# A change to a kernel

A Trainium2 kernel in raw Bass. Each change is traced through the code before it is run; then its result is given, and at the end why.

## The inputs

From the reference program:

~~~python
kernel_name = 'mk_prb_d2_jaxref_r8_2c4117'
~~~

The reference program's inputs, by name, type and shape:

~~~text
L0_attn_x: float32 [2, 1024, 128]
L0_attn_in_proj_w: float32 [512, 128]
L0_attn_conv_w: float32 [256, 1, 4]
L0_attn_conv_b: float32 [256]
L0_attn_A_log: float32 [256, 64]
L0_attn_B_w: float32 [64, 256]
L0_attn_C_w: float32 [64, 256]
L0_attn_D_param: float32 [256]
L0_attn_dt_w: float32 [256, 256]
L0_attn_dt_b: float32 [256]
L0_attn_out_proj_w: float32 [128, 256]
L0_attn_norm_w: float32 [128]
L0_ffn_router_gate: float32 [8, 128]
L0_ffn_w_gate: float32 [8, 512, 128]
L0_ffn_router_up: float32 [8, 128]
L0_ffn_w_up: float32 [8, 512, 128]
L0_ffn_router_down: float32 [8, 512]
L0_ffn_w_down: float32 [8, 128, 512]
L1_attn_Wq: float32 [16, 128, 64]
L1_attn_Wk: float32 [16, 128, 64]
L1_attn_Wv: float32 [16, 128, 64]
L1_attn_Wo: float32 [1024, 128]
L1_attn_gamma: float32 [128]
L1_attn_beta: float32 [128]
L1_ffn_w_up: float32 [512, 128]
L1_ffn_w_down: float32 [128, 512]
~~~

## The kernel

This version passes the check below. Parts that the changes do not touch are left out, as marked.

~~~python
import numpy as np
import concourse.bass as bass
from concourse import mybir
from collections import namedtuple
from contextlib import ExitStack
FP32 = mybir.dt.float32
BF16 = mybir.dt.bfloat16
FP32R = mybir.dt.float32r
U32 = mybir.dt.uint32
ALU = mybir.AluOpType
ACT = mybir.ActivationFunctionType
AX = mybir.AxisListType
P = 128
B, S, D = 2, 1024, 128
T = B * S
NT = T // P
BLK = 512
INNER, STATE, KW = 256, 64, 4
DH = INNER // P
E, FF = 8, 512
KC = FF // P
H, HS = 16, 64
HP = H // 2
QT = S // P
EPS_LN, EPS_RMS, EPS_LN2, EPS_T = 1e-5, 1e-6, 1e-3, 1e-8
UN = 16
UNITS = STATE // UN
PER = BLK // P
NB = T // BLK
NEG = -1.0e30
V_NORM, V_CB, V_DTB, V_D = 0, 1, 1 + DH, 1 + 2 * DH
V_CW = 1 + 3 * DH
V_A = V_CW + DH * KW
VECS = V_A + DH * STATE
class Memory:
    pass
def prepare(nc, d, m, ps):
    with ExitStack() as ctx:
        sb = lambda n, s, t=FP32: ctx.enter_context(nc.sbuf_tensor(n, s, t))
        sem = lambda n: ctx.enter_context(nc.semaphore(n))
        X = sb("X", [P, NT, D])
        XR = sb("XR", [P, NT, D])
        xrT = m.dt[:, 0, :]
        XP = m.u_mem[:, :].rearrange("p (a s) -> p a s", s=KW - 1 + S)
# ... lines 45 to 123 left out
        def _(pool):
            nc.gpsimd.memset(XP[:, :, 0:KW - 1], 0.0).then_inc(consts, 1)
            nc.gpsimd.memset(m.zeros[:, :], 0.0)
            nc.gpsimd.memset(m.PT[:, UNITS * B * 2, :], 0.0)
            pool.wait_ge(ln_done, NT)
            nc.gpsimd.tensor_tensor(m.acc[:, :, :], X[:, :, :], xn[:, :, :], ALU.add).then_inc(lg, 1)
            pool.wait_ge(xc_done, 4)
            pool.wait_ge(dt_done, 1)
            nc.gpsimd.tensor_tensor(m.u[:, 1, 0:S], m.dt[:, 1, 0:S], xc[:, 1, 0:S], ALU.mult)
            pool.wait_ge(dt_done, 2)
            nc.gpsimd.tensor_tensor(m.u[:, 1, S:T], m.dt[:, 1, S:T], xc[:, 1, S:T], ALU.mult)
# ... lines 135 to 157 left out
            def silu_xc(b):
                for c in range(DH):
                    i = b * DH + c
                    act.wait_ge(cv_ready, i + 1)
                    nc.scalar.activation(xc[:, c, b * S:(b + 1) * S], cv[i], ACT.Silu).then_inc(xc_done, 1)
            def high_parts(b):
                for blk in (2 * b, 2 * b + 1):
                    act.wait_ge(mm_bc, blk + 1)
                    nc.scalar.copy(bc_p[0][:, blk * BLK:(blk + 1) * BLK], ps[blk % 2][:, :]).then_inc(bc_hi, 1)
            def absolutes(b):
                for i in range(4 * b, 4 * b + 4):
                    act.wait_ge(mm_dt, i + 1)
                    nc.scalar.activation(tile_of(m.dt, i), ps[dt_bank[i]][:, :], ACT.Abs, bias=dt_b[:, i % 2:i % 2 + 1]).then_inc(sp_abs, 1)
# ... lines 171 to 189 left out
        def _(dve):
            cnt = [0]
            def link(ins):
                cnt[0] += 1
                ins.then_inc(v, 1)
                dve.wait_ge(v, cnt[0])
# ... lines 196 to 203 left out
            link(ins)
            link(nc.vector.tensor_scalar(rr[:, 0, :], mv[:, :, 1], EPS_LN, None, ALU.add))
            link(nc.vector.reciprocal(rr[:, 1, :], rr[:, 0, :]))
            link(nc.vector.tensor_tensor(rr[:, 1, :], rr[:, 1, :], mv[:, :, 1], ALU.mult))
            nc.vector.tensor_scalar(rr[:, 1, :], rr[:, 1, :], EPS_RMS, None, ALU.add).then_inc(rr_in, 1)
            dve.wait_ge(rr_sqrt, 1)
            link(nc.vector.reciprocal(rr[:, :, :], rr[:, :, :]))
            dve.sem_inc(rr_done, 1)
            for t in range(NT):
                nc.vector.tensor_scalar(xn[:, t, :], X[:, t, :], mv[:, t, 0:1], rstd[:, t:t + 1], ALU.subtract, ALU.mult).then_inc(ln_done, 1)
            dve.wait_ge(ld_s, 16)
            nc.vector.tensor_copy(m.Dp[:, :], vec[:, V_D:V_D + DH])
            for q in range(4):
                dve.wait_ge(xn_T, 2 * q + 2)
                nc.vector.tensor_scalar(xrT[:, q * BLK:(q + 1) * BLK], ps[5 + 2 * (q % 2)][:, :], norm_w[:, 0:1], None, ALU.mult).then_inc(xr_out, 1)
            dve.wait_ge(ld_w, 80)
            dve.wait_ge(consts, 1)
# ... lines 221 to 234 left out
            def split(blk):
                c0 = slice(blk * BLK, (blk + 1) * BLK)
                dve.wait_ge(bc_hi, blk + 1)
                link(nc.vector.tensor_tensor(res[:, blk % 2, :], ps[blk % 2][:, :], bc_p[0][:, c0], ALU.subtract))
                link(nc.vector.tensor_copy(bc_p[1][:, c0], res[:, blk % 2, :]))
                nc.vector.tensor_tensor(bc_p[2][:, c0], res[:, blk % 2, :], bc_p[1][:, c0], ALU.subtract).then_inc(bc_done, 1)
            def relu(i):
                b = i // 4
                dve.wait_ge(sp_abs, i + 1)
                if i % 4 == 0:
                    dve.wait_ge(xc_done, 3 + b)
                nc.vector.tensor_scalar(rl[b][:, i % 2, (i // 2 % 2) * BLK:(i // 2 % 2 + 1) * BLK], ps[dt_bank[i]][:, :],
                                        dt_b[:, i % 2:i % 2 + 1], 0.0, ALU.add, ALU.max).then_inc(sp_relu, 1)
# ... lines 248 to 265 left out
            dve.wait_ge(rt_exp, 1)
            link(nc.vector.tensor_scalar(pr[:, :, 0], dif[:, :], 1.0, None, ALU.add))
            link(nc.vector.reciprocal(pr[:, :, 0], pr[:, :, 0]))
            link(nc.vector.tensor_tensor(pr[:, :, 1], pr[:, :, 0], dif[:, :], ALU.mult))
# ... lines 270 to 307 left out
            def product(bank, w, blk):
                for k in range(DH):
                    ins = nc.tensor.matmul(ps[bank][:, :], lhsT=w(k), rhs=xc[:, k, blk * BLK:(blk + 1) * BLK], start=(k == 0), stop=(k == DH - 1))
                return ins
# ... lines 312 to 329 left out
class GateProjectNorm:
    def __init__(self, nc, m, ps, ctx, yg):
        sb = lambda n, s, t=FP32: ctx.enter_context(nc.sbuf_tensor(n, s, t))
        sem = lambda n: ctx.enter_context(nc.semaphore(n))
        self.nc, self.m, self.ps, self.yg = nc, m, ps, yg
        self.st6, self.mv, self.r1 = sb("n_st6", [P, NT, 6]), sb("n_mv", [P, NT, 2]), sb("n_r", [P, NT])
        self.y_T, self.y_dx, self.y_gated, self.y_mm, self.y_acc = [sem(n) for n in ("y_T", "y_dx", "y_gated", "y_mm", "y_acc")]
        self.n_st, self.n_in, self.n_sqrt, self.n_rec, self.n_done, self.n_mm, self.n_cp = [sem(n) for n in (
            "n_stats", "n_in", "n_sqrt", "n_rec", "n_done", "n_mm", "n_cp")]
    def tiles(self, x, k):
        return x[:, PER * k:PER * (k + 1), :].rearrange("p t h -> p (t h)")
    def y_transposes(self, pe, i):
        nc, m, ps = self.nc, self.m, self.ps
        for h in range(DH):
            if i >= 2:
                pe.wait_ge(self.y_dx, 2 * (i - 2) + h + 1)
            for t in range(PER):
                j, c = divmod(t * DH + h, 4)
                ins = nc.tensor.transpose(ps[2 * (i % 2) + h][:, t * P:(t + 1) * P], m.u[:, j, i * BLK + c * P:i * BLK + (c + 1) * P], m.ident[:, :])
            ins.then_inc(self.y_T, 1)
    def project(self, pe, k):
        nc, m, ps, yg = self.nc, self.m, self.ps, self.yg
        pe.wait_ge(self.y_gated, 2 * k + 2)
        if k >= 2:
            pe.wait_ge(self.y_acc, k - 1)
        for t in range(PER):
            for h in range(DH):
                ins = nc.tensor.matmul(ps[4 + k % 2][:, t * P:(t + 1) * P], lhsT=yg[:, k % 2, h, t * P:(t + 1) * P], rhs=m.w_oT[:, h, :],
                                       start=(h == 0), stop=(h == DH - 1))
        ins.then_inc(self.y_mm, 1)
    def norm_transposes(self, pe, k):
        nc, m, ps = self.nc, self.m, self.ps
        pe.wait_ge(self.n_done, k + 1)
        if k >= 2:
            pe.wait_ge(self.n_cp, k - 1)
        for j in range(PER):
            ins = nc.tensor.transpose(ps[6 + k % 2][:, j * P:(j + 1) * P], m.xn2[:, PER * k + j, :], m.ident[:, :])
        ins.then_inc(self.n_mm, 1)
    def gate(self, pool, k):
        for h in range(DH):
            pool.wait_ge(self.y_dx, 2 * k + h + 1)
            y = self.yg[:, k % 2, h, :]
            self.nc.gpsimd.tensor_tensor(y, y, self.m.sz_back[:, h, k * BLK:(k + 1) * BLK], ALU.mult).then_inc(self.y_gated, 1)
    def norm_copies(self, act, k):
        nc, m, ps, r1 = self.nc, self.m, self.ps, self.r1
        c = slice(PER * k, PER * (k + 1))
        act.wait_ge(self.n_in, k + 1)
        nc.scalar.activation(r1[:, c], r1[:, c], ACT.Sqrt).then_inc(self.n_sqrt, 1)
        act.wait_ge(self.n_done, k + 1)
        nc.scalar.copy(self.tiles(m.yatt, k), self.tiles(m.xn2, k))
        act.wait_ge(self.n_mm, k + 1)
        nc.scalar.copy(m.xn2T[:, k * BLK:(k + 1) * BLK], ps[6 + k % 2][:, :]).then_inc(self.n_cp, 1)
    def add_D(self, dve, i):
        nc, m, ps = self.nc, self.m, self.ps
        for h in range(DH):
            dve.wait_ge(self.y_T, 2 * i + h + 1)
            if i >= 2:
                dve.wait_ge(self.y_mm, i - 1)
            nc.vector.scalar_tensor_tensor(self.yg[:, i % 2, h, :], m.xc_back[:, h, i * BLK:(i + 1) * BLK], m.Dp[:, h:h + 1],
                                           ps[2 * (i % 2) + h][:, :], ALU.mult, ALU.add).then_inc(self.y_dx, 1)
    def norm(self, dve, k):
        nc, m, ps, st6, mv, r1 = self.nc, self.m, self.ps, self.st6, self.mv, self.r1
        c = slice(PER * k, PER * (k + 1))
        dve.wait_ge(self.y_mm, k + 1)
        nc.vector.tensor_tensor(self.tiles(m.acc, k), ps[4 + k % 2][:, :], self.tiles(m.acc, k), ALU.add).then_inc(self.y_acc, 1)
        dve.wait_ge(self.y_acc, k + 1)
        for t in range(PER * k, PER * (k + 1)):
            ins = nc.vector.bn_stats(st6[:, t, :], m.acc[:, t, :])
        ins.then_inc(self.n_st, 1)
        dve.wait_ge(self.n_st, 2 * k + 1)
        for t in range(PER * k, PER * (k + 1)):
            ins = nc.vector.bn_aggr(mv[:, t, :], st6[:, t, :])
        ins.then_inc(self.n_st, 1)
        dve.wait_ge(self.n_st, 2 * k + 2)
        nc.vector.tensor_scalar(r1[:, c], mv[:, c, 1], EPS_LN, None, ALU.add).then_inc(self.n_in, 1)
        dve.wait_ge(self.n_sqrt, k + 1)
        nc.vector.reciprocal(r1[:, c], r1[:, c]).then_inc(self.n_rec, 1)
        dve.wait_ge(self.n_rec, k + 1)
        for t in range(PER * k, PER * (k + 1)):
            ins = nc.vector.tensor_scalar(m.xn2[:, t, :], m.acc[:, t, :], mv[:, t, 0:1], r1[:, t:t + 1], ALU.subtract, ALU.mult)
        ins.then_inc(self.n_done, 1)
def scan_and_experts(nc, d, m, ps):
    with ExitStack() as ctx:
        sb = lambda n, s, t=FP32: ctx.enter_context(nc.sbuf_tensor(n, s, t))
        sem = lambda n: ctx.enter_context(nc.semaphore(n))
        RA, RD, RH, RB = 4, 4, 2, 4
        AHEAD = 4
        Bs = sb("Bs", [P, RB, BLK])
        dA = m.dA
        dBx = sb("dBx", [P, RD, DH, BLK])
        hh = dBx
        hC = sb("hC", [P, RH, DH, BLK])
        carry = sb("carry", [P, STATE, DH])
        cbb = sb("cbb", [P, 2 * E, P])
        xs = sb("xs", [P, 2 * E, P])
        act_mem = sb("gate_act", [P, 2, FF])
        sg, gg = act_mem[:, 0, :], act_mem[:, 1, :]
        eo = act_mem[:, :, :].rearrange("p a n -> p (a n)")
        inter = sb("inter", [P, FF])
        interT = sb("interT", [P, KC, P])
        Ld = sb("Ld", [P, E])
        top = sb("topd", [P, E])
        idx = sb("idxd", [P, E], U32)
        idf = sb("idfd", [P, 2])
        dif = sb("difd", [P, 1])
        edif = sb("edif", [P, 1])
        pr = sb("prd", [P, 2])
        cd = sb("cd", [P, 2, E])
        psB, psC, psY, G, U = ps[0:2], ps[2:4], ps[4:6], ps[6], ps[7]
        s_psB, s_Bs, s_dA, s_dBx, s_psC, s_scan, s_hC, s_y, s_carry = [sem(n) for n in (
            "psB_full", "Bs_full", "dA_full", "dBx_full", "psC_full", "scanned", "hC_full", "y_added", "carried")]
        s_cbb, s_xs, s_gate, s_up, s_tanh, s_gg, s_int, s_intT, s_intE, s_lg, s_lgc, s_dif, s_exp, s_dn0, s_dn1, s_cd, s_cmb, s_sum, s_out, s_q = [
            sem(n) for n in ("cbb_full", "xs_full", "gate_done", "up_done", "tanh_done", "gg_done",
                             "inter_done", "interT_mm", "interT_done", "logits_mm", "logits_out", "dif_done", "exp_done", "down0", "down1",
                             "weights_done", "weighted", "summed", "tile_out", "dve_own")]
        s_zero, s_at, s_yout, s_init = sem("carry_zero"), sem("reached"), sem("y_out"), sem("first_set")
        s_back = [sem("loaded_back0"), sem("loaded_back1")]
        OFF = 4
        ALL = B * 2 * STATE
        behind = GateProjectNorm(nc, m, ps, ctx, hC)
        block = ctx.enter_context(nc.Block())
        def loops(eng, body, start_block, end_block):
            with eng.Fori(0, B, 1) as b:
                cb = b * (2 * STATE)
                with eng.Fori(0, 2, 1) as tc:
                    ct = tc * STATE
                    start_block(cb, ct)
                    with eng.Fori(0, UNITS, 1) as ic:
                        body(cb, ct, ic * UN)
                    end_block(cb, ct)
        nothing = lambda cb, ct: None
        @block.sync
        def _(sp):
            rows = m.comb_dram.rearrange("t e n -> t (e n)")
            sp.dma_start(cbb[:, :, :].rearrange("p e n -> p (e n)"), rows[0:1, :].to_broadcast([P, 2 * E * P])).then_inc(s_cbb, 16)
            def body(cb, ct, n0):
                q = (cb + ct + n0) // UN
                sp.wait_ge(s_xs, 2 * q + 2)
                sp.dma_start(cbb[:, :, :].rearrange("p e n -> p (e n)"),
                             rows[bass.ds(q + 1, 1), :].to_broadcast([P, 2 * E * P])).then_inc(s_cbb, 16)
            loops(sp, body, nothing, nothing)
            sp.wait_ge(s_cbb, 16 * (NT + 1))
            sp.dma_start(m.wqkv[:, :, :], d.wqkv[0]).then_inc(s_cbb, 16)
            sp.wait_ge(s_cbb, 16 * (NT + 2))
        @block.scalar
        def _(act):
            act.sem_inc(s_Bs, OFF)
            act.sem_inc(s_dA, OFF)
            def copy_B(N, s):
                act.wait_ge(s_psB, N + (s + 1))
                act.wait_ge(s_dBx, N + (OFF + s - RB + 1))
                nc.scalar.copy(Bs[:, s % RB, :], psB[s % 2][:, :]).then_inc(s_Bs, 1)
            def turned(q):
                act.wait_ge(s_intT, q + 1)
                nc.scalar.copy(interT[:, :, :].rearrange("p k n -> p (k n)"), G[:, :]).then_inc(s_intE, 1)
            def exp_dif(q):
                act.wait_ge(s_dif, q + 1)
                nc.scalar.activation(edif[:, :], dif[:, :], ACT.Exp).then_inc(s_exp, 1)
            def weigh(q, half):
                if half:
                    act.wait_ge(s_cd, q + 1)
                act.wait_ge((s_dn0, s_dn1)[half], q + 1)
                for j in range(4):
                    e = 4 * half + j
                    ins = nc.scalar.mul(eo[:, e * P:(e + 1) * P], (U, G)[half][:, j * P:(j + 1) * P], cd[:, 0, e:e + 1])
                ins.then_inc(s_cmb, 1)
            def body(cb, ct, n0):
                N = cb + ct + n0
                t0 = (cb + ct) * 8
                q = N // UN
                for s in range(UN):
                    copy_B(N, s)
                    act.wait_ge(s_scan, N + (OFF + s - RA + 1))
                    nc.scalar.activation(dA[:, s % RA, 0, :], m.dt[:, 0, bass.ds(t0, BLK)], ACT.Exp, scale=m.A[:, 0, bass.ds(n0 + s, 1)])
                    nc.scalar.activation(dA[:, s % RA, 1, :], m.dt[:, 1, bass.ds(t0, BLK)], ACT.Exp, scale=m.A[:, 1, bass.ds(n0 + s, 1)]).then_inc(s_dA, 1)
                    if s == 2:
                        turned(q)
                    if s == 5:
                        exp_dif(q)
                    if s == 7:
                        weigh(q, 1)
                    if s == 8:
                        weigh(q, 0)
                    if s == 13:
                        act.wait_ge(s_gate, q + 2)
                        act.wait_ge(s_out, q + 1)
                        nc.scalar.activation(sg, G[:, :], ACT.Tanh, scale=0.5).then_inc(s_tanh, 1)
            loops(act, body, nothing, nothing)
            act.wait_ge(s_gate, NT + 1)
            act.wait_ge(s_up, NT + 1)
            for b in range(B):
                act.dma_start(m.xc_back[:, :, b * S:(b + 1) * S], m.xc_dram[:, :, b * S:(b + 1) * S]).then_inc(s_back[b], 16)
                act.dma_start(m.sz_back[:, :, b * S:(b + 1) * S], m.sz_dram[:, :, b * S:(b + 1) * S]).then_inc(s_back[b], 16)
            for s in range(AHEAD - 2):
                copy_B(B * 2 * STATE, s)
            turned(NT)
            exp_dif(NT)
            weigh(NT, 1)
            weigh(NT, 0)
            for k in range(NB):
                behind.norm_copies(act, k)
        @block.gpsimd
        def _(pool):
            nc.gpsimd.memset(inter[:, :], 0.0).then_inc(s_int, 1)
            nc.gpsimd.memset(m.accx[:, 0, :], 0.0).then_inc(s_init, 1)
            pool.wait_ge(s_init, 1)
            pool.sem_inc(s_dBx, OFF)
            def add_up(q, sq):
                pool.wait_ge(s_cmb, 2 * q + 2)
                n = E * P
                for step in range(3):
                    n //= 2
                    if step:
                        pool.wait_ge(s_sum, sq + step)
                    nc.gpsimd.tensor_tensor(eo[:, 0:n], eo[:, 0:n], eo[:, n:2 * n], ALU.add).then_inc(s_sum, 1)
                pool.wait_ge(s_sum, sq + 3)
                pool.sem_inc(s_at, 1)
                a = m.accx[:, bass.ds(q, 1), :].rearrange("p a h -> p (a h)") if not isinstance(q, int) else m.accx[:, q, :]
                nc.gpsimd.tensor_tensor(a, a, eo[:, 0:P], ALU.add).then_inc(s_out, 1)
            def body(cb, ct, n0):
                N = cb + ct + n0
                t0 = (cb + ct) * 8
                q = N // UN
                for s in range(UN):
                    pool.wait_ge(s_Bs, N + (OFF + s + 1))
                    pool.wait_ge(s_hC, N + (OFF + s - RD + 1))
                    pool.sem_inc(s_at, 1)
                    nc.gpsimd.tensor_tensor(dBx[:, s % RD, :, :], m.u[:, :, bass.ds(t0, BLK)],
                                            Bs[:, s % RB, :].unsqueeze(1).to_broadcast([P, DH, BLK]), ALU.mult).then_inc(s_dBx, 1)
                    if s in (3, 6):
                        gu = s // 6
                        pool.wait_ge(s_cbb, q * 16 + 16)
                        pool.wait_ge((s_gate, s_up)[gu], q + 1)
                        pool.sem_inc(s_at, 1)
                        nc.gpsimd.tensor_tensor(xs[:, gu * E:(gu + 1) * E, :], cbb[:, gu * E:(gu + 1) * E, :],
                                                m.xnT[:, bass.ds(N * 8, P)].unsqueeze(1).to_broadcast([P, E, P]), ALU.mult).then_inc(s_xs, 1)
                    if s == 10:
                        add_up(q, 3 * q)
            loops(pool, body, nothing, nothing)
            pool.wait_ge(s_back[0], 32)
            behind.gate(pool, 0)
            behind.gate(pool, 1)
            add_up(NT, 3 * NT)
            pool.wait_ge(s_back[1], 32)
            behind.gate(pool, 2)
            behind.gate(pool, 3)
        @block.vector
        def _(dve):
            dve.sem_inc(s_scan, OFF)
            dve.sem_inc(s_hC, OFF)
            OWN = 7
            def link(ins):
                ins.then_inc(s_q, 1)
            def router(q, step):
                own = q * OWN
                if step == 0:
                    dve.wait_ge(s_lg, q + 1)
                    nc.vector.tensor_copy(Ld[:, :], G[:, 0:E]).then_inc(s_lgc, 1)
                if step == 1:
                    dve.wait_ge(s_init, 1)
                    dve.wait_ge(s_lgc, q + 1)
                    link(nc.vector.max(top[:, :], Ld[:, :]))
                if step == 2:
                    dve.wait_ge(s_q, own + 1)
                    nc.vector.tensor_tensor(dif[:, :], top[:, 1:2], top[:, 0:1], ALU.subtract).then_inc(s_dif, 1)
                    link(nc.vector.max_index(idx[:, :], top[:, :], Ld[:, :]))
                if step == 3:
                    dve.wait_ge(s_q, own + 2)
                    link(nc.vector.tensor_copy(idf[:, :], idx[:, 0:2]))
                if step == 4:
                    dve.wait_ge(s_exp, q + 1)
                    link(nc.vector.tensor_scalar(pr[:, 0:1], edif[:, :], 1.0, None, ALU.add))
                if step == 5:
                    dve.wait_ge(s_q, own + 4)
                    link(nc.vector.reciprocal(pr[:, 0:1], pr[:, 0:1]))
                    dve.wait_ge(s_q, own + 5)
                    link(nc.vector.tensor_tensor(pr[:, 1:2], pr[:, 0:1], edif[:, :], ALU.mult))
                if step == 6:
                    nc.vector.tensor_scalar(cd[:, 0, :], m.iota8[:, :], idf[:, 0:1], pr[:, 0:1], ALU.is_equal, ALU.mult)
                    dve.wait_ge(s_q, own + 6)
                    link(nc.vector.tensor_scalar(cd[:, 1, :], m.iota8[:, :], idf[:, 1:2], pr[:, 1:2], ALU.is_equal, ALU.mult))
                if step == 7:
                    dve.wait_ge(s_q, own + 7)
                    nc.vector.tensor_tensor(cd[:, 0, :], cd[:, 0, :], cd[:, 1, :], ALU.add).then_inc(s_cd, 1)
            def times_C(N, s):
                dve.wait_ge(s_psC, N + (s + 1))
                dve.wait_ge(s_y, N + (OFF + s - RH + 1))
                nc.vector.tensor_tensor(hC[:, s % RH, :, :], hh[:, s % RD, :, :],
                                        psC[s % 2][:, :].unsqueeze(1).to_broadcast([P, DH, BLK]), ALU.mult).then_inc(s_hC, 1)
            def body(cb, ct, n0):
                N = cb + ct + n0
                q = N // UN
                for s in range(UN):
                    dve.wait_ge(s_dA, N + (OFF + s + 1))
                    dve.wait_ge(s_dBx, N + (OFF + s + 1))
                    for h in range(DH):
                        ins = nc.vector.tensor_tensor_scan(hh[:, s % RD, h, :], dA[:, s % RA, h, :], dBx[:, s % RD, h, :],
                                                           carry[:, bass.ds(n0 + s, 1), h], ALU.mult, ALU.add)
                    ins.then_inc(s_scan, 1)
                    if 2 <= s < 6:
                        router(q, 2 * s - 4)
                    if s:
                        times_C(N, s - 1)
                    if 2 <= s < 6:
                        router(q, 2 * s - 3)
                    if s == 12:
                        dve.wait_ge(s_tanh, q + 1)
                        nc.vector.scalar_tensor_tensor(gg, sg, 1.0, G[:, :], ALU.add, ALU.mult).then_inc(s_gg, 1)
                    if s == 15:
                        dve.wait_ge(s_gg, q + 1)
                        dve.wait_ge(s_up, q + 2)
                        nc.vector.scalar_tensor_tensor(inter[:, :], gg, 0.5, U[:, :], ALU.mult, ALU.mult).then_inc(s_int, 1)
                    dve.wait_ge(s_scan, N + (OFF + s + 1))
                    nc.vector.tensor_scalar(carry[:, bass.ds(n0 + s, 1), :].rearrange("p n h -> p (n h)"), hh[:, s % RD, :, BLK - 1],
                                            1.0, None, ALU.mult).then_inc(s_carry, 1)
                times_C(N, UN - 1)
            with dve.Fori(0, B, 1) as b:
                cb = b * (2 * STATE)
                nc.vector.memset(carry[:, :, :], 0.0).then_inc(s_zero, 1)
                with dve.Fori(0, 2, 1) as tc:
                    ct = tc * STATE
                    dve.wait_ge(s_zero, b + 1)
                    dve.wait_ge(s_carry, cb + ct)
                    dve.sem_inc(s_at, 1)
                    with dve.Fori(0, UNITS, 1) as ic:
                        body(cb, ct, ic * UN)
                    dve.wait_ge(s_y, cb + ct + (OFF + STATE))
                    for j in range(2):
                        ins = nc.vector.tensor_scalar(m.u[:, j, bass.ds((cb + ct) * 8, BLK)], psY[j][:, :], 1.0, None, ALU.mult)
                    ins.then_inc(s_yout, 1)
            dve.wait_ge(s_back[0], 32)
            behind.add_D(dve, 0)
            for step in range(8):
                router(NT, step)
            for i in range(1, NB + 1):
                if i == NB // B:
                    dve.wait_ge(s_back[1], 32)
                if i < NB:
                    behind.add_D(dve, i)
                if i == NB:
                    dve.wait_ge(s_out, NT + 1)
                behind.norm(dve, i - 1)
        @block.tensor
        def _(pe):
            pe.sem_inc(s_y, OFF)
            pe.sem_inc(s_gate, 1)
            pe.sem_inc(s_up, 1)
            gate = [(0, e) for e in range(E)]
            up = [(1, e) for e in range(E)]
            plan = {6: gate[0:2], 7: gate[2:4], 8: gate[4:6], 9: gate[6:8],
                    10: up[0:2], 11: up[2:4], 12: up[4:5], 13: up[5:7], 14: up[7:8]}
            down = {1: [(0, 0), (0, 1)], 2: [(0, 2), (0, 3)], 3: [(1, 0), (1, 1)], 4: [(1, 2), (1, 3)]}
            def units(q, s):
                return m.PT[0:96, bass.ds(q + s // UN, 1), :].rearrange("p a t -> p (a t)")
            def bcast_B(N, q, s):
                if s >= 2 or not isinstance(N, int):
                    pe.wait_ge(s_Bs, N + (OFF + s - 2 + 1))
                nc.tensor.matmul(psB[s % 2][:, :], lhsT=m.sel[:, 0, s % UN, :], rhs=units(q, s), start=True, stop=True).then_inc(s_psB, 1)
            def bcast_C(N, q, s):
                pe.wait_ge(s_hC, N + (OFF + s - 2 + 1))
                nc.tensor.matmul(psC[s % 2][:, :], lhsT=m.sel[:, 1, s % UN, :], rhs=units(q, s), start=True, stop=True).then_inc(s_psC, 1)
            def add_y(N, s):
                pe.wait_ge(s_hC, N + (OFF + s + 1))
                for t in range(4):
                    for h in range(DH):
                        j = t * DH + h
                        ins = nc.tensor.matmul(psY[j // 4][:, (j % 4) * P:(j % 4 + 1) * P], lhsT=hC[:, s % RH, h, t * P:(t + 1) * P],
                                               rhs=m.ident[:, :], is_transpose=True, start=False, stop=False, skip_group_check=True)
                ins.then_inc(s_y, 1)
            def inter_T(q):
                pe.wait_ge(s_int, q + 1)
                for k in range(KC):
                    ins = nc.tensor.transpose(G[:, k * P:(k + 1) * P], inter[:, k * P:(k + 1) * P], m.ident[:, :])
                ins.then_inc(s_intT, 1)
            def down_products(q, s):
                if s == 1:
                    pe.wait_ge(s_intE, q + 1)
                    for k in range(KC):
                        ins = nc.tensor.matmul(G[:, 0:E], lhsT=interT[:, k, :], rhs=m.w_rdT[:, k, :], start=(k == 0), stop=(k == KC - 1))
                    ins.then_inc(s_lg, 1)
                for half, k in down.get(s, []):
                    if half and k == 0:
                        pe.wait_ge(s_lgc, q + 1)
                    ins = nc.tensor.matmul((U, G)[half][:, :], lhsT=interT[:, k, :],
                                           rhs=m.w_dnT[:, k, 4 * half:4 * half + 4, :].rearrange("p e h -> p (e h)"),
                                           start=(k == 0), stop=(k == KC - 1))
                    if k == KC - 1:
                        ins.then_inc((s_dn0, s_dn1)[half], 1)
            def body(cb, ct, n0):
                N = cb + ct + n0
                q = N // UN
                for s in range(UN):
                    if s == 0:
                        inter_T(q)
                    down_products(q, s)
                    for gu, e in plan.get(s, []):
                        if e == 0:
                            pe.wait_ge(s_xs, 2 * q + (1 + gu))
                            pe.wait_ge(s_cmb, 2 * q + (1 + gu))
                        ins = nc.tensor.matmul((G, U)[gu][:, :], lhsT=xs[:, gu * E + e, :], rhs=m.wT[gu][:, e, :], start=(e == 0), stop=(e == E - 1))
                        if e == E - 1:
                            ins.then_inc((s_gate, s_up)[gu], 1)
                    bcast_C(N, q, s + 1)
                    if s:
                        add_y(N, s - 1)
                    bcast_B(N, q, s + AHEAD)
                add_y(N, UN - 1)
            def start_block(cb, ct):
                for j in range(2):
                    nc.tensor.matmul(psY[j][:, :], lhsT=m.zeros[:, 0:P], rhs=m.zeros[:, :], start=True, stop=False, skip_group_check=True)
            def end_block(cb, ct):
                pe.wait_ge(s_yout, (cb + ct) // STATE + 1)
            for s in range(AHEAD):
                bcast_B(0, 0, s)
            bcast_C(0, 0, 0)
            loops(pe, body, start_block, end_block)
            inter_T(NT)
            pe.wait_ge(s_Bs, ALL + OFF + AHEAD - 2)
            behind.y_transposes(pe, 0)
            down_products(NT, 1)
            down_products(NT, 2)
            behind.y_transposes(pe, 1)
            down_products(NT, 3)
            down_products(NT, 4)
            behind.project(pe, 0)
            for i in range(2, NB + 2):
                if i < NB:
                    behind.y_transposes(pe, i)
                if i <= NB:
                    behind.project(pe, i - 1)
                if i == 2:
                    pe.wait_ge(s_cmb, 2 * NT + 2)
                behind.norm_transposes(pe, i - 2)
def attention(nc, d, m, psum):
    ORDER = [7, 0, 6, 1, 5, 2, 4, 3]
    items = []
    entries = []
    for b in range(B):
        mine = [("s", b, qt, h) for qt in ORDER for h in range(2)]
        for at, w in ((3, 0), (7, 1), (11, 2)):
            mine.insert(at + w, ("p", 1 - b, w, 0))
        entries += mine
    items = [e for e in entries if e[0] == "s"]
    NE, NI, NP = len(entries), len(items), len(items) // 2
    entry_of = [i for i, e in enumerate(entries) if e[0] == "s"]
    last_w = max(i for i, e in enumerate(entries) if e[0] == "p" and e[1] == 1)
    PRO = 3
    LT, LV, LP = 2, 4, 3
    entry = lambda k: entry_of[k % NI] + (k // NI) * NE
    with ExitStack() as ctx:
        sb = lambda n, s, t=FP32: ctx.enter_context(nc.sbuf_tensor(n, s, t))
        sem = lambda n: ctx.enter_context(nc.semaphore(n))
        wqkv = m.wqkv
        wo = sb("wo", [P, HP + 1, D])
        maskb = sb("maskb", [P, P], BF16)
        qs = [[sb(f"q{b}{h}", [P, S], FP32R) for h in range(2)] for b in range(B)]
        k_hi = [[sb(f"k_hi{b}{h}", [P, S], FP32R) for h in range(2)] for b in range(B)]
        k_lo = [[sb(f"k_lo{b}{h}", [P, S], FP32R) for h in range(2)] for b in range(B)]
        x_qk = sb("x_qk", [P, 2, S])
        q_lo = sb("q_lo", [P, S], FP32R)
        own = [slice(0, HS), slice(HS, P)]
        V = sb("V", [P, B, QT, P])
        Pr = sb("Pr", [P, 4, S])
        PT = sb("PTs", [P, 4, S])
        nmax = sb("nmax", [P, 2])
        rsum = sb("rsum", [P, 8])
        rinv = sb("rinv", [P, 8])
        cst = sb("t_cst", [P, P])
        asum = sb("t_as", [P, 2])
        thrs = sb("t_thr", [P, 4])
        wts = [sb("t_tu", [P, FF]), sb("t_td", [P, FF])]
        low = sb("t_low", [P, FF])
        sqx = sb("t_sqx", [P, NT, D])
        t_ld, t_as, t_thr, t_p = sem("t_ld"), sem("t_as"), sem("t_thr"), sem("t_pool")
        GHOST = BLK + P
        O = sb("O", [P, 2, P])
        OT = sb("OT", [P, 2, P])
        slot = [psum[:, 0:2, :].rearrange("p a t -> p (a t)"), psum[:, 2:4, :].rearrange("p a t -> p (a t)")]
        pPT = psum[:, 4:6, :].rearrange("p a t -> p (a t)")
        pO, pW = psum[:, 6, :], psum[:, 7, :]
        a_ld, a_w, a_z = sem("a_ld"), sem("a_w"), sem("a_zero")
        s_hi, s_lo, s_stk, s_mask = sem("a_high"), sem("a_low"), sem("a_stacked"), sem("a_masked")
        STK = 6 * 16
        s_full, s_free, s_max, s_T, s_ev, s_PV, s_norm, s_oT, s_oTs, s_Wo, s_add = [sem("a_" + n) for n in (
            "slot_full", "slot_free", "max", "PT_mm", "PT_out", "O_mm", "O_out", "OT_mm", "OT_out", "Wo_mm", "added")]
        OFF = 8
        block = ctx.enter_context(nc.Block())
        @block.sync
        def _(sp):
            sp.dma_start(wo[:, 1:HP + 1, :], d.wo).then_inc(a_ld, 16)
            sp.dma_start(maskb[:, :], d.maskb).then_inc(a_ld, 16)
            sp.dma_start(m.tw[0][:, :], d.t_upT).then_inc(t_ld, 16)
            sp.dma_start(m.tw[1][:, :], d.t_dnT).then_inc(t_ld, 16)
            sp.dma_start(cst[:, :], d.half_mean).then_inc(t_ld, 16)
            sp.dma_start(m.gb[:, 0, :], d.gamma.to_broadcast([P, D])).then_inc(t_ld, 16)
            sp.dma_start(m.gb[:, 1, :], d.beta.to_broadcast([P, D])).then_inc(t_ld, 16)
            def stack(g, b):
                def copy(to, src, h):
                    sp.dma_start(to[own[1 - h], :].bitcast(FP32), src[own[h], :].bitcast(FP32)).then_inc(s_stk, 16)
                sp.wait_ge(s_lo, 4 * g + 2)
                for h in range(2):
                    copy(qs[b][h], q_lo, h)
                sp.wait_ge(s_hi, 2 * g + 2)
                for h in range(2):
                    copy(k_hi[b][h], k_hi[b][h], h)
                sp.wait_ge(s_lo, 4 * g + 4)
                for h in range(2):
                    copy(k_lo[b][h], k_lo[b][h], h)
            stack(0, 0)
            with sp.Fori(0, HP, 1) as hp:
                stack(2 * hp + 1, 1)
                sp.wait_ge(s_full, hp * NE + (PRO + last_w + 1))
                sp.dma_start(wqkv[:, :, :].rearrange("p a e -> p (a e)"),
                             d.wqkv.rearrange("n p a e -> n p (a e)")[bass.ds(hp + 1, 1)].rearrange("n p e -> (n p) e")).then_inc(a_w, 16)
                stack(2 * hp + 2, 0)
            sp.wait_ge(s_stk, STK * (2 * HP + 1))
        @block.gpsimd
        def _(pool):
            nc.gpsimd.memset(V[:, 1, :, :], 0.0).then_inc(a_z, 1)
            nc.gpsimd.memset(Pr[:, 4 - LT:4, 0:GHOST], 0.0).then_inc(a_z, 1)
            nc.gpsimd.memset(wo[:, 0, :], 0.0).then_inc(a_z, 1)
            nc.gpsimd.memset(rsum[:, :], 1.0).then_inc(a_z, 1)
            def low_parts(g, b):
                for n in range(4):
                    w, h = n // 2, n % 2
                    pool.wait_ge(s_lo, 4 * g + n)
                    if h == 0:
                        pool.wait_ge(s_hi, 2 * g + 1 + w)
                    if n == 0:
                        pool.wait_ge(s_stk, g * STK)
                    low, high = (q_lo, k_lo[b][h])[w], (qs, k_hi)[w][b][h]
                    nc.gpsimd.tensor_tensor(low[own[h], :], x_qk[own[h], w, :], high[own[h], :].bitcast(FP32), ALU.subtract).then_inc(s_lo, 1)
# ... lines 862 to 871 left out
            for i in range(2):
                wi, wt, thr = m.tw[i], wts[i], thrs
                nc.gpsimd.tensor_scalar(wt[:, :], wi[:, :], thr[:, i:i + 1], None, ALU.is_gt).then_inc(t_p, 1)
                pool.wait_ge(t_p, done + 1)
                nc.gpsimd.tensor_scalar(low[:, :], wi[:, :], thr[:, 2 + i:3 + i], None, ALU.is_lt).then_inc(t_p, 1)
                pool.wait_ge(t_p, done + 2)
                nc.gpsimd.tensor_tensor(wt[:, :], low[:, :], wt[:, :], ALU.subtract).then_inc(t_p, 1)
# ... lines 879 to 888 left out
        def _(pe):
            pe.sem_inc(s_T, OFF - LT)
            pe.sem_inc(s_PV, OFF - LV)
            pe.sem_inc(s_oT, OFF - LP)
            pe.sem_inc(s_Wo, OFF - LP)
            def project(base, i, e, wbase):
                _, b, w, _ = e
                pe.wait_ge(s_free, base + (OFF + i - 1))
                if wbase is not None:
                    pe.wait_ge(a_w, wbase)
                if w < 2:
# ... lines 900 to 907 left out
            def scores(base, i, e):
                _, b, qt, h = e
                n = (qt + 1) * P
                pe.wait_ge(s_free, base + (OFF + i - 1))
                for c in range(0, n, BLK):
                    w = min(BLK, n - c)
                    for part in range(2):
                        ins = nc.tensor.matmul(slot[i % 2][:, c:c + w], lhsT=qs[b][h][:, qt * P:(qt + 1) * P], rhs=(k_hi, k_lo)[part][b][h][:, c:c + w],
                                               start=(part == 0), stop=(part == 1))
                ins.then_inc(s_full, 1)
            def values(base, k):
                _, b, qt, h = items[k % NI]
                pe.wait_ge(s_ev, base + (OFF + k + 1))
                pe.wait_ge(s_norm, base + (OFF + k))
                for t in range(qt + 1):
                    ins = nc.tensor.matmul(pO[:, 0:HS], lhsT=PT[:, k % 4, t * P:(t + 1) * P], rhs=V[:, b, t, h * HS:(h + 1) * HS],
                                           start=(t == 0), stop=(t == qt))
                ins.then_inc(s_PV, 1)
            def turn(base, ebase, k):
                _, b, qt, h = items[k % NI]
                pe.wait_ge(s_free, ebase + (OFF + PRO + entry(k) + 1))
                pe.wait_ge(s_ev, base + (OFF + k))
                for t in range(qt + 1):
                    ins = nc.tensor.transpose(pPT[:, t * P:(t + 1) * P], Pr[:, k % 4, t * P:(t + 1) * P], m.ident[:, :])
                ins.then_inc(s_T, 1)
            def pair_turn(pbase, kbase, p):
                pe.wait_ge(s_norm, kbase + (OFF + 2 * p + 2))
                pe.wait_ge(s_add, pbase + (OFF + p))
                nc.tensor.transpose(pW[:, 0:P], O[:, p % 2, :], m.ident[:, :]).then_inc(s_oT, 1)
            def pair_out(pbase, p, w):
                pe.wait_ge(s_oTs, pbase + (OFF + p + 1))
                nc.tensor.matmul(pW[:, 0:D], lhsT=OT[:, p % 2, :], rhs=w, start=True, stop=True).then_inc(s_Wo, 1)
            for w in range(3):
                project(0, w, ("p", 0, w, 0), None)
            pe.wait_ge(t_as, 1)
            nc.tensor.matmul(pW[:, 0:2], lhsT=cst[:, :], rhs=asum[:, :], start=True, stop=True).then_inc(t_thr, 1)
# ... lines 944 to 946 left out
            with pe.Fori(0, HP, 1) as hp:
                kb, eb, pb = hp * NI, hp * NE, hp * NP
                wo_of = lambda p: wo[:, bass.ds(hp + (0 if p < 0 else 1), 1), :].rearrange("p a e -> p (a e)")
                k = 0
                for i, e in enumerate(entries):
                    if e[0] == "p":
                        project(eb, PRO + i, e, None if e[1] == 1 else hp * 16 + 16)
                        continue
                    if k % (NI // B) == 0:
# ... lines 956 to 975 left out
        def _(act):
            act.sem_inc(s_free, OFF)
            act.sem_inc(s_oTs, OFF - LP)
            def projected(base, kbase, i, e, k, g):
                _, b, w, _ = e
                act.wait_ge(s_full, base + (i + 1))
                if w < 2:
                    if not isinstance(g, int):
                        act.wait_ge(s_lo, 4 * g)
                    scale = (HS ** -0.5, 1.0)[w]
                    nc.scalar.mul(x_qk[:, w, :], slot[i % 2], scale).then_inc(s_free, 1)
                else:
                    if k is not None:
                        act.wait_ge(s_PV, kbase + (OFF + k))
                    nc.scalar.copy(V[:, b, :, :].rearrange("p t e -> p (t e)"), slot[i % 2]).then_inc(s_free, 1)
            def high_parts(base, i, e):
                _, b, w, _ = e
                act.wait_ge(s_free, base + (OFF + i + 1))
                for h in range(2):
                    ins = nc.scalar.copy((qs, k_hi)[w][b][h][own[h], :], x_qk[own[h], w, :])
                ins.then_inc(s_hi, 1)
            def pair_copy(pbase, p):
                act.wait_ge(s_oT, pbase + (OFF + p + 1))
                act.wait_ge(s_Wo, pbase + (OFF + p - 1))
                nc.scalar.copy(OT[:, p % 2, :], pW[:, 0:P]).then_inc(s_oTs, 1)
            for w in range(3):
                projected(0, 0, w, ("p", 0, w, 0), None, 0)
                if w < 2:
                    high_parts(0, w, ("p", 0, w, 0))
# ... lines 1005 to 1026 left out
        def _(dve):
            dve.sem_inc(s_max, OFF)
            dve.sem_inc(s_ev, OFF - LT)
            dve.sem_inc(s_norm, OFF - LV)
            dve.sem_inc(s_add, OFF - LP)
            nc.vector.memset(PT[:, :, 0:GHOST], 0.0).then_inc(a_z, 1)
            nc.vector.memset(rinv[:, :], 1.0).then_inc(a_z, 1)
# ... lines 1034 to 1042 left out
            dve.wait_ge(t_thr, 1)
            nc.vector.tensor_scalar(thrs[:, 0:2], pW[:, 0:2], 1.0, None, ALU.mult)
            nc.vector.tensor_scalar(thrs[:, 2:4], pW[:, 0:2], -1.0, None, ALU.mult).then_inc(t_thr, 1)
            dve.wait_ge(a_z, 7)
            dve.wait_ge(a_ld, 32)
            def normalise(base, pbase, k):
                _, b, qt, h = items[k % NI]
                p = k // 2
                dve.wait_ge(s_PV, base + (OFF + k + 1))
                dve.wait_ge(s_ev, base + (OFF + k + 1))
                if h == 0:
                    dve.wait_ge(s_oT, pbase + (OFF + p - 1))
                nc.vector.tensor_scalar(O[:, p % 2, h * HS:(h + 1) * HS], pO[:, 0:HS], rinv[:, k % 8:k % 8 + 1], None, ALU.mult).then_inc(s_norm, 1)
            def evacuate(base, k):
                n = (items[k % NI][2] + 1) * P
                dve.wait_ge(s_T, base + (OFF + k + 1))
                dve.wait_ge(s_PV, base + (OFF + k - 3))
                nc.vector.reciprocal(rinv[:, k % 8:k % 8 + 1], rsum[:, k % 8:k % 8 + 1])
                nc.vector.tensor_copy(PT[:, k % 4, 0:n], pPT[:, 0:n]).then_inc(s_ev, 1)
            def add(pbase, p):
                _, b, qt, _ = items[(2 * p) % NI]
                dve.wait_ge(s_Wo, pbase + (OFF + p + 1))
                y = m.yatt[:, b * QT + qt, :]
                nc.vector.tensor_tensor(y, y, pW[:, 0:D], ALU.add).then_inc(s_add, 1)
# ... lines 1067 to 1092 left out
def ternary_and_last(nc, d, m, psum):
    with ExitStack() as ctx:
        sb = lambda n, s, t=FP32: ctx.enter_context(nc.sbuf_tensor(n, s, t))
        sem = lambda n: ctx.enter_context(nc.semaphore(n))
        w = m.tw
        hh = sb("t_h", [P, 4, FF])
        hT = sb("t_hT", [P, 2, KC, P])
        sq = sb("t_sq", [P, FF])
# ... lines 1101 to 1108 left out
        LAG = 3
        block = ctx.enter_context(nc.Block())
        @block.sync
        def _(sp):
            for g in range(2):
                sp.wait_ge(f_fin, g + 1)
                c = slice(g * NT // 2, (g + 1) * NT // 2)
                sp.dma_start(m.out[:, c, :], m.acc[:, c, :]).then_inc(f_out, 16)
            sp.wait_ge(f_out, 32)
        @block.tensor
        def _(pe):
            for t in range(NT + 2):
# ... lines 1121 to 1124 left out
                if 1 <= t <= NT:
# ... lines 1126 to 1129 left out
                    for k in range(KC):
                        ins = nc.tensor.transpose(ps[2 + j % 2][:, k * P:(k + 1) * P], hh[:, j % 4, k * P:(k + 1) * P], m.ident[:, :])
                    ins.then_inc(f_hT, 1)
                if t >= 2:
# ... lines 1134 to 1141 left out
        def _(act):
            nc.scalar.activation(rx[:, :], m.ssx[:, :], ACT.Sqrt, scale=1.0 / D).then_inc(f_xs, 1)
            act.wait_ge(f_xs, 2)
            for t in range(NT + LAG):
                if t < NT:
                    act.wait_ge(f_up, t + 1)
                    if t >= 4:
                        act.wait_ge(f_hT, t - 3)
                        act.wait_ge(f_sq, t - 3)
                    nc.scalar.activation(hh[:, t % 4, :], ps[t % 2], ACT.Gelu, scale=rx[:, t:t + 1]).then_inc(f_gelu, 1)
                if t == 4:
                    act.wait_ge(l_in, 1)
# ... lines 1154 to 1161 left out
        def _(pool):
            for k, (a, b, op) in enumerate(((m.yatt, 0, ALU.mult), (m.yatt, 1, ALU.add))):
                pool.wait_ge(l_done, 1)
                if k:
                    pool.wait_ge(l_pool, k)
                nc.gpsimd.tensor_tensor(a, a, m.gb[:, b, :].unsqueeze(1).to_broadcast([P, NT, D]), op).then_inc(l_pool, 1)
            pool.wait_ge(l_pool, 2)
            nc.gpsimd.tensor_tensor(m.acc, m.acc, m.yatt, ALU.add).then_inc(l_pool, 1)
        @block.vector
        def _(dve):
            cnt = [0]
            def link(ins):
                cnt[0] += 1
                ins.then_inc(f_v, 1)
                dve.wait_ge(f_v, cnt[0])
            dve.wait_ge(f_xs, 1)
            link(nc.vector.tensor_scalar(rx[:, :], rx[:, :], EPS_T, None, ALU.add))
            nc.vector.reciprocal(rx[:, :], rx[:, :]).then_inc(f_xs, 1)
            for t in range(NT):
                ins = nc.vector.bn_stats(st6[:, t, :], m.yatt[:, t, :])
            link(ins)
            for t in range(NT):
# ... lines 1184 to 1187 left out
                if t:
                    dve.wait_ge(f_sq, t)
                nc.vector.tensor_tensor_reduce(out=sq[:, :], in0=hh[:, t % 4, :], in1=hh[:, t % 4, :], scale=1.0, scalar=0.0,
                                               op0=ALU.mult, op1=ALU.add, accum_out=ssh[:, t:t + 1]).then_inc(f_sq, 1)
                if t == 1:
                    for u in range(NT):
                        ins = nc.vector.bn_aggr(mv[:, u, :], st6[:, u, :])
                    link(ins)
                    nc.vector.tensor_scalar(r1[:, :], mv[:, :, 1], EPS_LN2, None, ALU.add).then_inc(l_in, 1)
                if t == 5:
                    dve.wait_ge(l_sqrt, 1)
# ... lines 1199 to 1204 left out
            dve.wait_ge(f_sqr, 1)
            link(nc.vector.tensor_scalar(rh[:, :], rh[:, :], EPS_T, None, ALU.add))
            link(nc.vector.reciprocal(rh[:, :], rh[:, :]))
            dve.wait_ge(l_pool, 3)
# ... lines 1209 to 1213 left out
def both_layers(nc, d, out, stage=3):
    with ExitStack() as ctx:
        sb = lambda n, s, t=FP32: ctx.enter_context(nc.sbuf_tensor(n, s, t))
        psum = ctx.enter_context(nc.psum_tensor("psum", [P, 8, BLK], FP32))
# ... lines 1218 to 1230 left out
        with ExitStack() as mamba:
            sb = lambda n, s, t=FP32: mamba.enter_context(nc.sbuf_tensor(n, s, t))
            dram = lambda n, s: nc.dram_tensor(n, s, FP32, kind="Internal").ap()
# ... lines 1234 to 1250 left out
        sb = lambda n, s, t=FP32: ctx.enter_context(nc.sbuf_tensor(n, s, t))
# ... lines 1252 to 1291 left out
INPUTS = ["x", "vec", "w_inT", "w_bcT", "w_dtT", "w_oT", "w_rT", "w_rdT", "w_gT", "w_uT", "w_dnT", "wqkv", "wo", "gamma", "beta",
          "t_upT", "t_dnT", "half_mean", "maskb", "ident", "iota8", "sel"]
def kernel(**inputs):
    import concourse.bacc as bacc
    from concourse.bass_utils import run_bass_kernel_spmd
    arrays = layout({k: np.asarray(v) for k, v in inputs.items()})
    nc = bacc.Bacc("TRN2", target_bir_lowering=False, num_devices=1)
    d = namedtuple("Inputs", INPUTS)(*[nc.dram_tensor("in_" + n, arrays[n].shape, mybir.dt.from_np(arrays[n].dtype), kind="ExternalInput").ap()
                                       for n in INPUTS])
    out = nc.dram_tensor("out", (P, NT, D), FP32, kind="ExternalOutput").ap()
    both_layers(nc, d, out)
    r = run_bass_kernel_spmd(nc, [{"in_" + n: arrays[n] for n in INPUTS}], core_ids=[0])
    return r.results[0]["out"].transpose(1, 0, 2).reshape(B, S, D)
~~~

## The check

Each version is built for the chip and then run in the instruction-level simulator with its race detector on. The run must end, and the outputs must be finite and agree with the reference within bounds. A version can fail by a data race, a semaphore race, a deadlock, NaN or inf, wrong values, a read of memory that it has not written, or a refusal by the build. The simulator fills memory that was never written with NaN and refuses most reads of bytes that still belong to an earlier tile.

## Change 1, to the kernel above

~~~diff
--- before.py
+++ after.py
@@ -534,6 +534,7 @@
             nc.gpsimd.memset(m.accx[:, 0, :], 0.0).then_inc(s_init, 1)
             pool.wait_ge(s_init, 1)
             pool.sem_inc(s_dBx, OFF)
+            pool.sem_inc(s_carry, OFF // 2)
             def add_up(q, sq):
                 pool.wait_ge(s_cmb, 2 * q + 2)
                 n = E * P
@@ -553,6 +554,7 @@
                 for s in range(UN):
                     pool.wait_ge(s_Bs, N + (OFF + s + 1))
                     pool.wait_ge(s_hC, N + (OFF + s - RD + 1))
+                    pool.wait_ge(s_carry, N // 2 + (OFF // 2 + (s - RD) // 2 + 1))
                     pool.sem_inc(s_at, 1)
                     nc.gpsimd.tensor_tensor(dBx[:, s % RD, :, :], m.u[:, :, bass.ds(t0, BLK)],
                                             Bs[:, s % RB, :].unsqueeze(1).to_broadcast([P, DH, BLK]), ALU.mult).then_inc(s_dBx, 1)
@@ -639,9 +641,11 @@
                         dve.wait_ge(s_gg, q + 1)
                         dve.wait_ge(s_up, q + 2)
                         nc.vector.scalar_tensor_tensor(inter[:, :], gg, 0.5, U[:, :], ALU.mult, ALU.mult).then_inc(s_int, 1)
-                    dve.wait_ge(s_scan, N + (OFF + s + 1))
-                    nc.vector.tensor_scalar(carry[:, bass.ds(n0 + s, 1), :].rearrange("p n h -> p (n h)"), hh[:, s % RD, :, BLK - 1],
-                                            1.0, None, ALU.mult).then_inc(s_carry, 1)
+                    if s % 2:
+                        dve.wait_ge(s_scan, N + (OFF + s + 1))
+                        r = (s - 1) % RD
+                        nc.vector.tensor_scalar(carry[:, bass.ds(n0 + s - 1, 2), :], hh[:, r:r + 2, :, BLK - 1],
+                                                1.0, None, ALU.mult).then_inc(s_carry, 1)
                 times_C(N, UN - 1)
             with dve.Fori(0, B, 1) as b:
                 cb = b * (2 * STATE)
@@ -649,7 +653,7 @@
                 with dve.Fori(0, 2, 1) as tc:
                     ct = tc * STATE
                     dve.wait_ge(s_zero, b + 1)
-                    dve.wait_ge(s_carry, cb + ct)
+                    dve.wait_ge(s_carry, (cb + ct) // 2 + OFF // 2)
                     dve.sem_inc(s_at, 1)
                     with dve.Fori(0, UNITS, 1) as ic:
                         body(cb, ct, ic * UN)
~~~

### Trace

1. Hunks in order.
 - Pool gains `pool.sem_inc(s_carry, OFF // 2)`, an offset of 2 on `s_carry`.
 - Pool's `dBx` step gains a wait on `s_carry`.
 - DVE's carry copy now runs only for odd s. It copies two states from slots r and r+1 of `hh` into two rows of `carry`. The wait on `s_scan` before it moves under `if s % 2`.
 - The block-start wait becomes `(cb + ct) // 2 + OFF // 2`.

2. Counts at block start. With cb=ct=0 the DVE wait is 2, met only by Pool's increment, since DVE has made none yet. At ct=64 it is 34: 32 pair copies plus 2. At cb=128 it is 66: 64 copies plus 2. The last block asks 98 after 96 copies. Pool's increment needs only its own memset and `s_init`, so no cycle arises here.

3. Could two incrementing engines make `s_carry` a semaphore race? DVE's first copy follows its wait for 2, so Pool's increment is ordered before every DVE increment. Pool's own waits follow its increment. The wait for 2 closes this.

4. Pool's wait is `N // 2 + (OFF // 2 + (s - RD) // 2 + 1)`.
 - N=0: s=0,1 ask 1; s=2,3 ask 2; s=4,5 ask 3 (pair 0,1 copied); s=15 asks 8, meaning six copies, pair 10,11.
 - N=16, s=0: asks 9, seven copies, pair 12,13. Slot 0 last held state 12, so it is right.
 - N=240, s=15: asks 128, that is 126 copies, pair 250,251. The state four back is 251.
 The slot is not overwritten before its pair copy. That copy needs scans only up to s-3 at most, so `dBx` at s does not wait on itself: no deadlock.

5. Operands of the pair copy. s=1 gives r=0, s=3 gives r=2, s=5 gives r=0, s=15 gives r=2, so `hh[:, r:r + 2, :, BLK - 1]` stays in four slots and has shape [128, 2, 2]. `carry[:, bass.ds(n0 + s - 1, 2), :]` is also [128, 2, 2]; its last start is 48+14=62, rows 62 and 63. All fp32 in SBUF, with partitions on dim 0. Legal on DVE. The wait `N + (OFF + s + 1)` covers scans s-1 and s, since one engine's later completion stands for the earlier, as `cd[:, 0, :]` before the last `s_q` link already relies on.

6. What else did the removed even-s wait serve? Before the change each step ended with `dve.wait_ge(s_scan, N + (OFF + s + 1))`. The next step then ran `times_C(N, s - 1)`, which reads `hh[:, s % RD, :, :]` for that scan. For odd s the state s-1 is even, and its scan now has no wait at the end of its own step.

7. First trip, N=0. Step 0: DVE issues two scans (h=0,1) writing `hh` slot 0, the second incrementing `s_scan` to 5; no wait follows. Step 1: DVE waits for `s_dA` 6 and `s_dBx` 6, issues two scans on slot 1, then `times_C(0, 0)`, which waits `s_psC` 1 and `s_y` 3 and reads slot 0. The wait for `s_scan` 6 comes only after that multiply.

8. Does another wait order scan 0 before it?
 - `s_dA` at s=1 rests on `s_scan` for state 1-4, met by the offset.
 - `s_dBx` rests on `s_hC`, `s_Bs` and `s_carry`, all for earlier states.
 - `s_psC` 1 comes from `bcast_C(0, 0, 0)`, which waits `s_hC` 3, met by the offset 4.
 - `s_y` 3 is met by the offset 4.
 None is raised after scan 0. The chain is open.

9. Middle and last trips. At s=3, `router(q, 2)` waits `s_q` own+1 from an instruction issued after scan 2, which orders it; at s=5, `router(q, 6)` waits own+6, issued after scan 4. At s=7, 9, 11, 13, 15 no router runs, and the `s_gg` wait at s=15 comes after `times_C(N, 14)`. So states 0, 6, 8, 10, 12 and 14 of each unit stay open; the final `times_C(N, 15)` is covered by the odd wait.

10. Does DVE queue order suffice? The Trainium skill's Vector page says the DRAIN does not make a same-engine read-after-write safe, and that a semaphore is one remedy. It also lists one intervening DVE op as removing the measured staleness; two scans intervene here. So silicon values may well survive. As an ordering fact, though, no completion of scan 0 is awaited before the read, and this kernel otherwise awaits its own results, even the long-finished carries at block start.

11. Weighing. Counts, shapes and ring reuse hold. The first fault met is `times_C(0, 0)` reading slot 0 of `hh` with nothing ordering it after the scan, present on every schedule. Expected: the race detector reports a data race on `hh`. The remaining doubt is whether the intervening scans count as order.

Verdict before the run: it fails with a data race (chance of passing: 14 in 100).

### Result

The version failed with a data race.

~~~text
RaceCondition: Single-core race (core 0)
READ(dBx) without proper synchronization with prior op WRITE(dBx) which is DVE instruction #176, but this READ is only synchronized with DVE instructions through #175.
Prior Instruction I-1457 : DVE TensorScalarPtr out=[dt.float32@dBx_set:[[4096, 128], [1, 512]]] in=[dt.float32@keep_set:[[6144, 128], [1, 512]], dt.float32@carry_set:R[DVE_tmp_1462][[128, 128], [2, 1]], dt.float32@dBx_set:[[4096, 128], [1, 512]]] op0=AluOpType.mult reverse0=False op1=AluOpType.add reverse1=False apply_transpose=False is_tensor_scalar_addr=False is_scalar_tensor_tensor=True is_tensor_tensor_scan=True negate_second_output=False 
Current Instruction I-1497 : DVE TensorTensor wait:S[y_added]>=R[DVE_tmp_1494] out=[dt.float32@hC_set:[[2048, 128], [1, 1024]]] in=[dt.float32@dBx_set:[[4096, 128], [1, 1024]], dt.float32@psum_set+1024:[[4096, 128], [0, 2], [1, 512]]] op=AluOpType.mult  update:S[hC_full]++1
~~~

## Trying a fix

Steps 6 to 8 found it. DVE #176 (I-1457) is the later `h` scan into `dBx`, aliased `hh`, and I-1497 is the multiply of `times_C`, synchronized only through #175. The repair must order that read after its scan; a wait inside `times_C` serves every caller while the paired copy stays.

~~~diff
--- before.py
+++ after.py
@@ -615,4 +615,5 @@
                     nc.vector.tensor_tensor(cd[:, 0, :], cd[:, 0, :], cd[:, 1, :], ALU.add).then_inc(s_cd, 1)
             def times_C(N, s):
+                dve.wait_ge(s_scan, N + (OFF + s + 1))
                 dve.wait_ge(s_psC, N + (s + 1))
                 dve.wait_ge(s_y, N + (OFF + s - RH + 1))
~~~

In step s the multiply for s-1 now waits for `s_scan` N+OFF+s, already issued, so it adds no cycle. The scan of step s may increment uncounted, but its increment follows the counted one on the same engine. The wait for state 15 is redundant. Pair-copy reads, the `s_carry` counts and ring reuse hold by steps 2 to 5. The remaining risk is a second fault hidden behind this first race. Chance of passing: 88 in 100.

The patched version passed the check.

The run confirms that the wait in `times_C` closes the race and that no second fault follows; the patched version was not run on a chip. It cures the fault and keeps the pair copy. The try's "later `h` scan" is wrong: I-1457's `dBx` operand has no offset, so it is the `h` = 0 scan. Besides state 15, the wait is redundant for every other odd state and, by step 9, for states 2 and 4. Only the multiply's freedom to run before its scan completes goes.

## Why change 1 failed

Before change 1, `dve.wait_ge(s_scan, N + (OFF + s + 1))` ran in every step. It guarded the carry copy and also the next step's `times_C(N, s - 1)`.

The rule is in the message and in the Trainium skill's Vector page: queue order and DRAIN do not make a same-engine read-after-write safe. That page also says one intervening DVE op removed the measured staleness. At least two scans intervene here, so a chip may well read correctly.

The trace in hindsight. The forecast was right. Step 6 found the lost double duty of the wait, and steps 7 and 8 decided it by showing that no other wait orders scan 0.

Step 8 is false in one phrase: `s_dBx` rests on waits "all for earlier states". Pool's `s_Bs` wait is `N + (OFF + s + 1)`, 6 at s=1, which is state 1's own copy. That copy needs only `s_psB` 2 and `s_dBx` 2, so the conclusion stands.

The other counts recompute: 34, 66 and 98 at block starts, 128 at the last Pool wait, and open states 0, 6, 8, 10, 12 and 14. The pass of the patched version agrees with them.

The failing result settles step 11's doubt: for the race detector, intervening scans do not count as order.

To carry over. When a semaphore wait on one engine is made conditional or batched, list every later read or write that relied on it, on that engine or through its semaphores on another, not only the instruction directly below it, and look for another wait that still covers each one.
